# A change to a kernel

A Trainium2 kernel in raw Bass. Each change is traced through the code before it is run; then its result is given, and at the end why.

## The inputs

The reference program's inputs, by name, type and shape:

~~~text
x: float32 [4, 512, 128]
ctx_1024: float32 [4, 32, 128]
L0_xattn_Wq: float32 [128, 128]
L0_xattn_Wk: float32 [128, 128]
L0_xattn_Wv: float32 [128, 128]
L0_xattn_gru_wih: float32 [384, 128]
L0_xattn_gru_whh: float32 [384, 128]
L0_xattn_gru_bih: float32 [384]
L0_xattn_gru_bhh: float32 [384]
L0_xattn_slot_norm_w: float32 [128]
L0_xattn_input_norm_w: float32 [128]
L0_ffn_Wg: float32 [128, 8]
L0_ffn_W1: float32 [8, 128, 512]
L0_ffn_W2: float32 [8, 512, 128]
~~~

## The kernel

This version passes the check below. Parts that the changes do not touch are left out, as marked.

~~~python
import concourse.bass as bass
from concourse import mybir
from contextlib import ExitStack
def slot_attention_and_switch_ffn(
    nc: bass.Bass,
    x: bass.AP,
    ctx_in: bass.AP,
    Wq: bass.AP,
    Wk: bass.AP,
    Wv: bass.AP,
    wih: bass.AP,
    whh: bass.AP,
    bih: bass.AP,
    bhh: bass.AP,
    slot_w: bass.AP,
    input_w: bass.AP,
    Wg: bass.AP,
    W1: bass.AP,
    W2: bass.AP,
    out: bass.AP,
):
    f32 = mybir.dt.float32
    f32r = mybir.dt.float32r
    bf16 = mybir.dt.bfloat16
    ALU = mybir.AluOpType
    ACT = mybir.ActivationFunctionType
    AX = mybir.AxisListType.X
    P = 128
    B, N, D = x.shape
    M = ctx_in.shape[1]
    G3 = wih.shape[0]
    E = Wg.shape[1]
    H = W1.shape[2]
    CAP = N // E
    NG = 2
    BG = B // NG
    C = N // P
    CG = BG * C
    J = H // P
    NP = E // 2
    KG = BG * M
    NH = N // 2
    HS = [(hf, i) for hf in range(2) for i in range(BG)]
    SQ = 32
    NB = NH // SQ
    ITERS = 3
    HALVES = ITERS * NG
    EPS_RMS = 1e-6
    EPS_ATT = 1e-6
    EPS_LN = 1e-5
    SCALE = float(D) ** -0.5
    STEPS = NG * NP
    DROPPED = 1024.0
    ctx = ExitStack()
    with ctx:
        def sb(name, shape, dt=f32):
            return ctx.enter_context(nc.sbuf_tensor(name, shape, dt))
        def sem(name):
            return ctx.enter_context(nc.semaphore(name))
        def sems(name, n):
            return [sem(f"{name}{i}") for i in range(n)]
# ... lines 62 to 75 left out
        whhT = sb("whhT", [P, G3])
        PnT = sb("PnT", [P, B * M])
        kvT = sb("kvT", [P, 2, B * M])
        Msc = sb("Msc", [P, B * M])
        VW = [sb(f"VW{g}", [P, G3]) for g in range(NG)]
# ... lines 81 to 86 left out
        fold = sb("fold", [P, P])
# ... lines 88 to 100 left out
        mse = [sb(f"mse{g}", [P, NB]) for g in range(NG)]
        rho = [sb(f"rho{g}", [P, NB]) for g in range(NG)]
        rhoT = [sb(f"rhoT{g}", [P, NH]) for g in range(NG)]
        sc = [sb(f"sc{g}", [P, NH]) for g in range(NG)]
        smax = [sb(f"smax{g}", [P, 1]) for g in range(NG)]
        nmax = [sb(f"nmax{g}", [P, 1]) for g in range(NG)]
        omax = [sb(f"omax{g}", [KG, 1]) for g in range(NG)]
        esum = [sb(f"esum{g}", [P, 1]) for g in range(NG)]
        einv = [sb(f"einv{g}", [P, 1]) for g in range(NG)]
# ... lines 110 to 113 left out
        msT = attn
# ... lines 115 to 144 left out
        y_rows = nc.dram_tensor("y_rows", [BG * E * CAP, D], f32)
# ... lines 146 to 155 left out
        ps = ctx.enter_context(nc.psum_tensor("ps", [P, 8, N], f32))
        bank = [ps[:, i, :] for i in range(8)]
        gate_bank = [ps[:, 2 * i:2 * i + 2, :] for i in range(BG)]
        RV = [a[:, :, 0:NH] for a in gate_bank]
        HV = [a[:, :, NH:N] for a in gate_bank]
        ZV = [ps[:, 2 * (BG + i):2 * (BG + i) + 2, 0:NH] for i in range(BG)]
        sc_ps, ms_ps = bank[4][:, NH:N], bank[5][:, NH:N]
        sum_ps, den_ps = bank[6][:, NH:NH + 1], bank[7][:, NH:N]
        acc_bank = [bank[4], bank[5]]
        back2_bank = [bank[4], bank[5], bank[0], bank[1]]
        choice_bank = [bank[6], bank[0]]
        row_bank = [bank[4], bank[5]]
        disp_bank = [bank[6], bank[7], bank[0], bank[1]]
        x_bank = [bank[6], bank[7]]
        norm_bank = [ps[:, 6, :], ps[:, 7, :], ps[:, 6, :], None]
        late_x_bank = [bank[4], bank[5]]
        last_ZV = [ps[:, 4:6, NH:N], ps[:, 4:6, 0:NH]]
        vw_bank = [bank[2], bank[3]]
        hid_bank = [bank[6], bank[7]]
        y_bank = [bank[2], bank[3]]
        back_bank = [bank[0], bank[1], bank[2], bank[3]]
        x_in = sems("x_in", B)
        ctx_in_s, wkv_in, wq_in, wih_in, whh_in = (sem(n) for n in ("ctx_ld", "wkv_ld", "wq_ld", "wih_ld", "whh_ld"))
        norms_in, bias_in, wg_in = sem("norms_ld"), sem("bias_ld"), sem("wg_ld")
        w1_in, w2_in = sem("w1_ld"), sem("w2_ld")
        out_done = sem("out_done")
        ysb, y_put, idx, y_zero = (sem(n) for n in ("ysb", "y_put", "idx", "y_zero"))
        y_got = sems("y_got", BG)
        pool_set, dve_set, fold_set = (sem(n) for n in ("pool_set", "dve_set", "fold_set"))
        xstat, xmv, xrstd, xnorm, xnT, hinit, xTp, xTc = (
            sem(n) for n in ("xstat", "xmv", "xrstd", "xnorm", "xnT", "hinit", "xTp", "xTc"))
        cssq, crho, cnorm, wtr, wtr_c, kv_p, kv_c, m_p, m_c, vw_p, vw_c, hb_set = (
            sem(n) for n in ("cssq", "crho", "cnorm", "wtr", "wtr_c", "kv_p", "kv_c", "m_p", "m_c", "vw_p", "vw_c", "hb_set"))
        names = ["h_ready", "sq", "ms", "msT", "mse", "rho", "rhoT", "smax", "nmax", "exp", "einv",
                 "den", "denT", "denc", "deni", "rdT", "attn", "omax", "fmx", "fold",
                 "rh", "xn", "zp", "tr", "hn", "hb", "q", "tz", "zh", "n", "c"]
        S = [{k: sem(f"{k}_{'AB'[g]}") for k in names} for g in range(NG)]
        x2T, x2P, x2st, x2mv, x2rs, x2nm, x2ln, x2c, xhi, xlv = (
            sem(n) for n in ("x2T", "x2P", "x2st", "x2mv", "x2rs", "x2nm", "x2ln", "x2c", "xhi", "xlv"))
        lgP, lmx, dl, gl, lx, ls, gt, fi, fm, mk, posP, pl = (
# ... lines 196 to 200 left out
        def batch(g, i):
            return BG * g + i
        def update_bank(g, i, t):
            return last_ZV[i] if (g, t) == (NG - 1, ITERS - 1) else ZV[i]
        def halves(a):
            return a.rearrange("p (f n) -> p f n", f=2)
        @block.sync
        def _(sp):
            def load_x(b):
                sp.dma_start(x_tok[:, b * C:(b + 1) * C, :],
                             x[b].rearrange("(c p) d -> p c d", p=P)).then_inc(x_in[b], 16)
# ... lines 212 to 234 left out
        def _(pool):
# ... lines 236 to 257 left out
            nc.gpsimd.tensor_scalar(rho_c[:, :], ssq[:, :], 1.0 / D, EPS_RMS, ALU.mult, ALU.add).then_inc(crho, 1)
            pool.wait_ge(crho, 1)
            nc.gpsimd.tensor_tensor(rho_c[:, :], rho_c[:, :], mhalf[:, 0:1], ALU.pow).then_inc(crho, 1)
            def x_rstd(b):
                cs = slice(b * C, (b + 1) * C)
                pool.wait_ge(xmv, (b + 1) * C)
                nc.gpsimd.tensor_scalar(rstd[:, cs], mv[:, cs, 1], 1.0, EPS_LN, ALU.mult, ALU.add).then_inc(xrstd, 1)
                pool.wait_ge(xrstd, 2 * b + 1)
                nc.gpsimd.tensor_tensor(rstd[:, cs], rstd[:, cs], mhalf[:, 0:C], ALU.pow).then_inc(xrstd, 1)
            x_rstd(0)
            x_rstd(1)
            def rho_step(g, t):
                s = S[g]
                pool.wait_ge(s["msT"], t + 1)
                nc.gpsimd.tensor_scalar(mse[g][:, :], msT[g][:, :].rearrange("p (j q) -> p j q", q=SQ)[:, :, 0],
                                        1.0, EPS_RMS, ALU.mult, ALU.add).then_inc(s["mse"], 1)
                pool.wait_ge(s["mse"], t + 1)
                nc.gpsimd.tensor_tensor(rho[g][:, :], mse[g][:, :], mhalf[:, 0:NB], ALU.pow).then_inc(s["rho"], 1)
            def x2_rstd(b):
                cs = slice(b * C, (b + 1) * C)
                pool.wait_ge(x2mv, (b + 1) * C)
                nc.gpsimd.tensor_scalar(rstd[:, cs], mv[:, cs, 1], 1.0, EPS_LN, ALU.mult, ALU.add).then_inc(x2rs, 1)
                pool.wait_ge(x2rs, 2 * b + 1)
                nc.gpsimd.tensor_tensor(rstd[:, cs], rstd[:, cs], mhalf[:, 0:C], ALU.pow).then_inc(x2rs, 1)
            x_rstd(2)
# ... lines 283 to 286 left out
                rho_step(og, ot)
            for b in range(B):
                x2_rstd(b)
            nc.gpsimd.memset(y_tok[:, :, :], 0.0).then_inc(y_zero, 1)
            def fetch_rows(b):
                for n in range(b * C, (b + 1) * C):
                    nc.gpsimd.indirect_dma_start(
                        out=y_tok[:, n, :], out_offset=None, in_=y_rows.ap(),
                        in_offset=bass.IndirectOffsetOnAxis(ap=row_of[:, n:n + 1], axis=0),
                        bounds_check=BG * E * CAP - 1, oob_is_err=False).then_inc(y_got[b], 16)
            pool.wait_ge(y_zero, 1)
            pool.wait_ge(idx, BG)
            pool.wait_ge(y_put, 16 * NP)
            fetch_rows(0)
            fetch_rows(1)
        @block.scalar
        def _(act):
# ... lines 304 to 310 left out
            def x_out(b):
                act.wait_ge(xTp, b + 1)
                nc.scalar.activation(xT[:, b, :], x_bank[b][:, :], ACT.Copy).then_inc(xTc, 1)
# ... lines 314 to 319 left out
            nc.scalar.activation(whhT[:, 0:2 * D], bank[1][:, 0:2 * D], ACT.Copy, scale=0.5)
            nc.scalar.activation(whhT[:, 2 * D:G3], bank[1][:, 2 * D:G3], ACT.Copy, scale=0.25).then_inc(wtr_c, 1)
            nc.scalar.activation(cols[:, 0:6], bank[1][:, G3:G3 + 6], ACT.Copy).then_inc(wtr_c, 1)
            act.wait_ge(kv_p, 1)
            nc.scalar.activation(kvT[:, :, :], bank[0][:, 0:2 * B * M].rearrange("p (a m) -> p a m", a=2),
                                 ACT.Copy).then_inc(kv_c, 1)
            def square(g, i, t):
                s, b = S[g], batch(g, i)
                act.wait_ge(s["h_ready"], BG * t + i + 1)
                nc.scalar.activation(h2[:, b, :], h[:, b, :], ACT.Square, scale=0.5).then_inc(s["sq"], 1)
            def first_slots(b):
                act.wait_ge(xnT, b + 1)
                if b < 3:
                    nc.scalar.activation(h[:, b, :], norm_bank[b], ACT.Copy, scale=2.0).then_inc(S[b // BG]["h_ready"], 1)
                else:
                    nc.scalar.activation(halves(h[:, b, :]), ZV[0], ACT.Copy, scale=2.0).then_inc(S[b // BG]["h_ready"], 1)
            def vw_out(g):
                act.wait_ge(vw_p, g + 1)
                nc.scalar.activation(VW[g][:, :], vw_bank[g][:, 0:G3], ACT.Copy).then_inc(vw_c, 1)
            def wih_out():
                act.wait_ge(wtr, 5)
                nc.scalar.activation(wihT[:, :], bank[2][:, 0:G3], ACT.Copy).then_inc(wtr_c, 1)
            def exps(g, t):
                s = S[g]
                act.wait_ge(s["nmax"], t + 1)
                nc.scalar.activation(ex[g][:, :], sc[g][:, :], ACT.Exp, bias=nmax[g][:, 0:1],
                                     accum_out=esum[g][:, 0:1]).then_inc(s["exp"], 1)
            def reset(g, i, t):
                s, b, k = S[g], batch(g, i), BG * t + i + 1
                act.wait_ge(s["rh"], k)
                nc.scalar.activation(halves(r_b[:, b, :]), RV[i], ACT.Tanh, bias=half_b[:, 0:1],
                                     scale=0.5).then_inc(s["tr"], 1)
            def bias_n(g, i, t):
                s, k = S[g], BG * t + i + 1
                act.wait_ge(s["hn"], k)
                nc.scalar.activation(HV[i], HV[i], ACT.Identity, bias=half_b[:, 2:3]).then_inc(s["hb"], 1)
            def update(g, i, t):
                s, b, k = S[g], batch(g, i), BG * t + BG - i
                act.wait_ge(s["zp"], k)
                nc.scalar.activation(halves(z_b[:, b, :]), update_bank(g, i, t), ACT.Tanh, bias=half_b[:, 1:2],
                                     scale=0.5).then_inc(s["tz"], 1)
            def candidate(g, i, t):
                s, b, k = S[g], batch(g, i), BG * t + i + 1
                act.wait_ge(s["xn"], k)
                nc.scalar.activation(halves(n_b[:, b, :]), HV[i], ACT.Tanh, bias=cols[:, 2:3]).then_inc(s["n"], 1)
            def x2_out(b):
                cs = slice(b * C, (b + 1) * C)
                act.wait_ge(x2P, b + 1)
                nc.scalar.activation(x2_tok[:, cs, :], back2_bank[b][:, :].rearrange("p (c d) -> p c d", d=D),
                                     ACT.Copy).then_inc(x2c, 1)
            def x2_norm(b):
                act.wait_ge(x2nm, b + 1)
                for c in range(b * C, (b + 1) * C):
                    nc.scalar.activation(xln[:, c, :], x2_tok[:, c, :], ACT.Identity, bias=nmr[:, c:c + 1],
                                         scale=rstd[:, c:c + 1]).then_inc(x2ln, 1)
            def x_high(b):
                cs = slice(b * C, (b + 1) * C)
                act.wait_ge(x2ln, (b + 1) * C)
                nc.scalar.activation(x_hi[:, cs, :], xln[:, cs, :], ACT.Copy).then_inc(xhi, 1)
            def gate_exp(g):
                cs = slice(g * CG, (g + 1) * CG)
                act.wait_ge(gl, g + 1)
                nc.scalar.activation(lex[:, cs, :], lg[:, cs, :], ACT.Exp).then_inc(lx, 1)
            def dispatched_out(b):
                act.wait_ge(xeP, b + 1)
                nc.scalar.activation(xe[:, :, b, :], disp_bank[b][:, :].rearrange("p (e c) -> p e c", c=CAP),
                                     ACT.Copy).then_inc(xeC, 1)
            def rows_out(b):
                act.wait_ge(srP, b - BG + 1)
                nc.scalar.activation(srow[:, b, :], row_bank[b % BG][:, :], ACT.Copy).then_inc(srC, 1)
            def gelu_table():
                act.wait_ge(dve_set, 3)
                nc.scalar.activation(gelu_one[:, :], mhalf[:, 0:1], ACT.Gelu_apprx_tanh)
# ... lines 393 to 396 left out
            square(0, 1, 0)
            vw_out(0)
            vw_out(1)
            act.wait_ge(hb_set, 3)
            bias_n(0, 0, 0)
            first_slots(2)
            bias_n(0, 1, 0)
            exps(0, 0)
            square(1, 0, 0)
            first_slots(3)
            square(1, 1, 0)
            for half in range(HALVES - 1):
                t, g = divmod(half, NG)
                ot, og = divmod(half + 1, NG)
# ... lines 411 to 421 left out
                bias_n(og, 1, ot)
            t, g = ITERS - 1, NG - 1
            x2_out(0)
            x2_out(1)
            reset(g, 0, t)
            reset(g, 1, t)
            update(g, 1, t)
            x2_norm(0)
            x_high(0)
            update(g, 0, t)
            x2_norm(1)
            x_high(1)
            dispatched_out(0)
            gate_exp(0)
            gelu_table()
            dispatched_out(1)
            def gelu(s):
                if s == 1:
                    act.wait_ge(S[0]["h_ready"], BG * (ITERS + 1))
                if s >= 2:
                    act.wait_ge(yP, s - 1)
                for e in range(2):
                    act.wait_ge(hidP, 2 * s + e + 1)
                    nc.scalar.activation(hid[s % 2][:, e, :, :],
                                         hid_bank[e][:, :].rearrange("p (j s) -> p j s", j=J),
                                         ACT.Gelu_apprx_tanh).then_inc(hidC, 1)
            def y_out(s):
                act.wait_ge(yP, s + 1)
                nc.scalar.activation(y_sb[:, s, :, :],
                                     y_bank[s % 2][:, 0:BG * D].rearrange("p (b d) -> p b d", d=D),
                                     ACT.Copy).then_inc(ysb, 1)
            def y_high(s):
                act.wait_ge(yP, s + 1)
                if s >= NP + 2:
                    act.wait_ge(accP, s - NP - 1)
                nc.scalar.activation(y_hi[:, s % 2, 0:BG, :],
                                     y_bank[s % 2][:, 0:BG * D].rearrange("p (b d) -> p b d", d=D),
                                     ACT.Copy).then_inc(yh, 1)
            def summed_out(b):
                act.wait_ge(accD, b - BG + 1)
                nc.scalar.activation(oT[:, b, :], acc_bank[b % BG][:, :], ACT.Copy).then_inc(oTs, 1)
            gelu(0)
            candidate(g, 0, t)
            candidate(g, 1, t)
            gelu(1)
            y_out(0)
            x2_out(2)
            x2_out(3)
            x2_norm(2)
# ... lines 471 to 497 left out
        def _(dve):
# ... lines 499 to 507 left out
            def x_stats(b):
                dve.wait_ge(x_in[b], 16)
                for c in range(b * C, (b + 1) * C):
                    v.bn_stats(stats[:, c, :], x_tok[:, c, :]).then_inc(xstat, 1)
                for c in range(b * C, (b + 1) * C):
                    dve.wait_ge(xstat, c + 1)
                    v.bn_aggr(mv[:, c, :], stats[:, c, :]).then_inc(xmv, 1)
            def x_norm(b):
                dve.wait_ge(xrstd, 2 * b + 2)
                for c in range(b * C, (b + 1) * C):
                    v.tensor_scalar(xn_tok[:, c, :], x_tok[:, c, :], mv[:, c, 0:1], rstd[:, c:c + 1],
                                    ALU.subtract, ALU.mult).then_inc(xnorm, 1)
# ... lines 520 to 530 left out
            dve.wait_ge(m_p, 1)
            v.tensor_scalar(Msc[:, :], bank[3][:, 0:B * M], cols[:, 6:7], 0.5 * SCALE, ALU.mult, ALU.mult).then_inc(m_c, 1)
            v.tensor_copy(Wg_c[:, :], bank[3][:, 256:256 + E]).then_inc(m_c, 1)
            def squares(g, t):
                dve.wait_ge(S[g]["ms"], t + 1)
                v.transpose(msT[g][:, :], ms_ps).then_inc(S[g]["msT"], 1)
            def spread_rho(g, t):
                s = S[g]
                dve.wait_ge(s["rho"], t + 1)
                v.transpose(rhoT[g][:, :].rearrange("p (j q) -> p j q", q=SQ),
                            rho[g][:, :].unsqueeze(2).broadcast_to([P, NB, SQ])).then_inc(s["rhoT"], 1)
            def scaled_scores(g, t):
                s = S[g]
                dve.wait_ge(s["rhoT"], t + 1)
                if g == 1:
                    dve.wait_ge(S[0]["tz"], BG * (t + 1))
                elif t > 0:
                    dve.wait_ge(S[1]["tz"], BG * t)
                v.tensor_tensor_reduce(out=sc[g][:, :], in0=sc_ps, in1=rhoT[g][:, :], scale=1.0,
                                       scalar=-3.0e38, op0=ALU.mult, op1=ALU.max,
                                       accum_out=smax[g][:, 0:1]).then_inc(s["smax"], 1)
            def maxima(g, t):
                s = S[g]
                dve.wait_ge(s["smax"], t + 1)
                v.tensor_scalar(omax[g][:, :], smax[g][KG:P, :], -1.0, None, ALU.mult).then_inc(s["omax"], 1)
                dve.wait_ge(s["omax"], t + 1)
                v.scalar_tensor_tensor(out=nmax[g][0:KG, :], in0=smax[g][0:KG, :], scalar=-1.0, in1=omax[g][:, :],
                                       op0=ALU.mult, op1=ALU.min).then_inc(s["fmx"], 1)
                dve.wait_ge(s["fmx"], t + 1)
                v.tensor_copy(nmax[g][KG:P, :], nmax[g][0:KG, :]).then_inc(s["nmax"], 1)
            def softmax_scale(g, t):
                s = S[g]
                dve.wait_ge(s["fold"], t + 1)
                v.reciprocal(einv[g][:, :], sum_ps).then_inc(s["einv"], 1)
            def inv_denominators(g, t):
                s = S[g]
                dve.wait_ge(s["den"], t + 1)
                v.transpose(msT[g][:, :], den_ps).then_inc(s["denT"], 1)
                dve.wait_ge(s["denT"], t + 1)
                v.tensor_scalar(denc[g][:, :], msT[g][:, :].rearrange("p (j q) -> p j q", q=SQ)[:, :, 0],
                                EPS_ATT, None, ALU.add).then_inc(s["denc"], 1)
                dve.wait_ge(s["denc"], t + 1)
                v.reciprocal(deni[g][:, :], denc[g][:, :]).then_inc(s["deni"], 1)
            def spread_inv(g, t):
                s = S[g]
                dve.wait_ge(s["deni"], t + 1)
                v.transpose(rhoT[g][:, :].rearrange("p (j q) -> p j q", q=SQ),
                            deni[g][:, :].unsqueeze(2).broadcast_to([P, NB, SQ])).then_inc(s["rdT"], 1)
            def attention(g, t):
                s = S[g]
                dve.wait_ge(s["rdT"], t + 1)
                v.scalar_tensor_tensor(out=attn[g][:, :], in0=ex[g][:, :], scalar=einv[g][:, 0:1],
                                       in1=rhoT[g][:, :], op0=ALU.mult, op1=ALU.mult).then_inc(s["attn"], 1)
            def reset_hn(g, i, t):
                s, b, k = S[g], batch(g, i), BG * t + i + 1
                dve.wait_ge(s["tr"], k)
                dve.wait_ge(s["hb"], k)
                v.scalar_tensor_tensor(out=HV[i], in0=halves(r_b[:, b, :]), scalar=1.0, in1=HV[i],
                                       op0=ALU.add, op1=ALU.mult).then_inc(s["q"], 1)
            def kept_slots(g, i, t):
                s, b, k = S[g], batch(g, i), BG * t + i + 1
                dve.wait_ge(s["tz"], BG * t + BG - i)
                v.scalar_tensor_tensor(out=d_b[:, b, :], in0=z_b[:, b, :], scalar=1.0, in1=h[:, b, :],
                                       op0=ALU.add, op1=ALU.mult).then_inc(s["zh"], 1)
            def weigh_n(g, i, t):
                s, b, k = S[g], batch(g, i), BG * t + i + 1
                dve.wait_ge(s["tz"], BG * t + BG - i)
                dve.wait_ge(s["n"], k)
                v.scalar_tensor_tensor(out=n_b[:, b, :], in0=z_b[:, b, :], scalar=-1.0, in1=n_b[:, b, :],
                                       op0=ALU.add, op1=ALU.mult).then_inc(s["c"], 1)
            def new_slots(g, i, t):
                s, b, k = S[g], batch(g, i), BG * t + i + 1
                dve.wait_ge(s["c"], k)
                dve.wait_ge(s["zh"], BG * t + BG - i)
                v.scalar_tensor_tensor(out=h[:, b, :], in0=d_b[:, b, :], scalar=0.5, in1=n_b[:, b, :],
                                       op0=ALU.mult, op1=ALU.subtract).then_inc(s["h_ready"], 1)
            def final_x(b):
                g, i = b // BG, b % BG
                dve.wait_ge(xTc if b < BG else xTp, b + 1)
                dve.wait_ge(S[g]["h_ready"], BG * ITERS + i + 1)
                v.scalar_tensor_tensor(out=xT[:, b, :], in0=h[:, b, :], scalar=0.5,
                                       in1=xT[:, b, :] if b < BG else late_x_bank[b - BG][:, :],
                                       op0=ALU.mult, op1=ALU.add).then_inc(x2T, 1)
            def half_biases():
                dve.wait_ge(wtr_c, 3)
                v.tensor_tensor(half_b[:, 0:2], cols[:, 0:2], cols[:, 3:5], ALU.add).then_inc(hb_set, 1)
                dve.wait_ge(hb_set, 1)
                v.tensor_scalar(half_b[:, 0:2], half_b[:, 0:2], 0.5, None, ALU.mult).then_inc(hb_set, 1)
                v.tensor_scalar(half_b[:, 2:3], cols[:, 5:6], 0.5, None, ALU.mult).then_inc(hb_set, 1)
            def x2_stats(b):
                dve.wait_ge(x2c, b + 1)
                for c in range(b * C, (b + 1) * C):
                    v.bn_stats(stats[:, c, :], x2_tok[:, c, :]).then_inc(x2st, 1)
                for c in range(b * C, (b + 1) * C):
                    dve.wait_ge(x2st, c + 1)
                    v.bn_aggr(mv[:, c, :], stats[:, c, :]).then_inc(x2mv, 1)
            def x2_shift(b):
                cs = slice(b * C, (b + 1) * C)
                dve.wait_ge(x2rs, 2 * b + 2)
                v.scalar_tensor_tensor(out=nmr[:, cs], in0=mv[:, cs, 0], scalar=-1.0, in1=rstd[:, cs],
                                       op0=ALU.mult, op1=ALU.mult).then_inc(x2nm, 1)
            def x_low(b):
                cs = slice(b * C, (b + 1) * C)
                dve.wait_ge(xhi, b + 1)
                v.tensor_tensor(x_lo[:, cs, :], xln[:, cs, :], x_hi[:, cs, :].bitcast(f32),
                                ALU.subtract).then_inc(xlv, 1)
            def wide(a, cs):
                return a[:, cs].unsqueeze(2).broadcast_to([P, cs.stop - cs.start, E])
            def choices(g):
                return choice_bank[g][:, 0:CG * E].rearrange("p (c e) -> p c e", e=E)
            def choose(g):
                cs = slice(g * CG, (g + 1) * CG)
                dve.wait_ge(lgP, BG * (g + 1))
                v.reduce_max(lmax[:, cs], choices(g), AX).then_inc(lmx, 1)
                dve.wait_ge(lmx, g + 1)
                v.tensor_tensor(lg[:, cs, :], choices(g), wide(lmax, cs), ALU.subtract).then_inc(dl, 1)
                dve.wait_ge(dl, g + 1)
                v.scalar_tensor_tensor(out=first[:, cs, :], in0=lg[:, cs, :], scalar=0.0, in1=rev[:, :, :],
                                       op0=ALU.is_ge, op1=ALU.mult).then_inc(fi, 1)
                dve.wait_ge(fi, g + 1)
                v.reduce_max(fmax[:, cs], first[:, cs, :], AX).then_inc(fm, 1)
                dve.wait_ge(fm, g + 1)
                v.tensor_tensor(mask[:, cs, :], first[:, cs, :], wide(fmax, cs), ALU.is_equal).then_inc(mk, 1)
            def place(g):
                cs = slice(g * CG, (g + 1) * CG)
                dve.wait_ge(posP, g + 1)
                v.tensor_tensor(mpos[:, cs, :], choices(g), mask[:, cs, :], ALU.mult).then_inc(pl, 1)
                dve.wait_ge(pl, 6 * g + 1)
                v.reduce_sum(posr[:, cs], mpos[:, cs, :], AX).then_inc(pl, 1)
                dve.wait_ge(pl, 6 * g + 2)
                v.tensor_scalar(over[:, cs], posr[:, cs], float(CAP), DROPPED, ALU.is_ge, ALU.mult).then_inc(pl, 1)
                v.scalar_tensor_tensor(out=slot0[:, cs], in0=fmax[:, cs], scalar=-float(CAP), in1=posr[:, cs],
                                       op0=ALU.mult, op1=ALU.add).then_inc(pl, 1)
                dve.wait_ge(pl, 6 * g + 4)
                v.scalar_tensor_tensor(out=slot[:, cs], in0=slot0[:, cs], scalar=float(CAP * E), in1=over[:, cs],
                                       op0=ALU.add, op1=ALU.add).then_inc(pl, 1)
                dve.wait_ge(pl, 6 * g + 5)
                v.tensor_copy(slot_r[:, cs], slot[:, cs]).then_inc(pl, 1)
            def dispatch_hot(b):
                if b >= 2:
                    dve.wait_ge(xeP, b - 1)
                for c in range(C):
                    v.tensor_scalar(disp[:, b % 2, c, :], slot_iota[:, :], slot[:, b * C + c:b * C + c + 1], None,
                                    ALU.is_equal).then_inc(dsp, 1)
            def scale_logits(g):
                cs = slice(g * CG, (g + 1) * CG)
                dve.wait_ge(x2rs, 2 * BG * (g + 1))
                v.tensor_tensor(lg[:, cs, :], lg[:, cs, :], wide(rstd, cs), ALU.mult).then_inc(gl, 1)
            def gates(g):
                cs = slice(g * CG, (g + 1) * CG)
                dve.wait_ge(lx, g + 1)
                v.reduce_sum(lsum[:, cs], lex[:, cs, :], AX).then_inc(ls, 1)
                dve.wait_ge(ls, g + 1)
                v.reciprocal(gate[:, cs], lsum[:, cs]).then_inc(gt, 1)
# ... lines 685 to 719 left out
                attention(og, ot)
                if t + 1 < ITERS:
                    squares(g, t + 1)
            t, g = ITERS - 1, NG - 1
            x2_stats(0)
            choose(0)
            x2_stats(1)
            x2_shift(0)
            place(0)
            dispatch_hot(0)
            x2_shift(1)
            x_low(0)
            dispatch_hot(1)
            scale_logits(0)
            x_low(1)
# ... lines 735 to 745 left out
            def combine_hot(s):
                g, k = divmod(s, NP)
                if k >= 2:
                    dve.wait_ge(accP, k - 1)
                for b in range(BG * g, BG * (g + 1)):
                    dve.wait_ge(srC, b - BG + 1)
                    v.tensor_scalar(comb[s % 2][:, b, :], srow[:, b, :], pair_iota[:, k:k + 1], None,
                                    ALU.is_equal).then_inc(cmb, 1)
            def y_low(s):
                dve.wait_ge(yh, s - NP + 1)
                if s >= NP + 2:
                    dve.wait_ge(accP, s - NP - 1)
                v.tensor_tensor(y_lo[:, s % 2, 0:BG, :],
                                y_bank[s % 2][:, 0:BG * D].rearrange("p (b d) -> p b d", d=D),
                                y_hi[:, s % 2, 0:BG, :].bitcast(f32), ALU.subtract).then_inc(yl, 1)
            def source_rows(i):
                cs = slice(i * C, (i + 1) * C)
                dve.wait_ge(pl, 5)
                v.tensor_scalar(row_of[:, cs], slot[:, cs], float(i * E * CAP), None, ALU.add).then_inc(idx, 1)
            def gated_rows(b):
                dve.wait_ge(y_got[b], 16 * C)
                for n in range(b * C, (b + 1) * C):
                    c = n - b * C
                    v.scalar_tensor_tensor(out=res[:, b, c * D:(c + 1) * D], in0=y_tok[:, n, :],
                                           scalar=gate[:, n:n + 1], in1=x2_tok[:, n, :],
                                           op0=ALU.mult, op1=ALU.add).then_inc(fin, 1)
            def gated_out(b):
                dve.wait_ge(backP, b - BG + 1)
                for c in range(C):
                    n = b * C + c
                    v.scalar_tensor_tensor(out=res[:, b, c * D:(c + 1) * D], in0=back_bank[b][:, c * D:(c + 1) * D],
                                           scalar=gate[:, n:n + 1], in1=x2_tok[:, n, :],
                                           op0=ALU.mult, op1=ALU.add).then_inc(fin, 1)
# ... lines 779 to 811 left out
        def _(pe):
            mm = nc.tensor.matmul
            tr = nc.tensor.transpose
            def keep_clock(n, to=2):
                for _ in range(n):
                    mm(bank[to][:, 0:N], ones_b[:, :], ones_b[:, 0:1].broadcast_to([P, N]), start=True, stop=True)
# ... lines 818 to 820 left out
            def x_T(b):
                pe.wait_ge(x_in[b], 16)
                if b == 2:
                    pe.wait_ge(S[1]["tz"], BG * ITERS)
                to = x_bank[b] if b < 2 else late_x_bank[b - 2]
                for c in range(C):
                    last = tr(to[:, c * P:(c + 1) * P], x_tok[:, b * C + c, :], ident[:, :])
                last.then_inc(xTp, 1)
            def norm_T(b):
                if b < 2:
                    pe.wait_ge(xTc, b + 1)
                if b == 2:
                    pe.wait_ge(S[0]["h_ready"], 1)
                if b == 3:
                    pe.wait_ge(S[0]["smax"], 1)
                pe.wait_ge(xnorm, (b + 1) * C)
                for c in range(C):
                    to = norm_bank[b][:, c * P:(c + 1) * P] if b < 3 else ZV[0][:, c // 2, c % 2 * P:(c % 2 + 1) * P]
                    last = tr(to, xn_tok[:, b * C + c, :], ident[:, :])
                last.then_inc(xnT, 1)
# ... lines 841 to 860 left out
            mm(bank[0][:, 0:B * M], WkvT[:, 0, :], PnT[:, :], start=True, stop=True)
            mm(bank[0][:, B * M:2 * B * M], WkvT[:, 1, :], PnT[:, :], start=True, stop=True).then_inc(kv_p, 1)
            pe.wait_ge(wih_in, 16)
            for a in range(3):
# ... lines 865 to 870 left out
            mm(bank[3][:, 0:B * M], Wq_t[:, :], kvT[:, 0, :], start=True, stop=True)
            mm(bank[3][:, 256:256 + E], center[:, :], Wg_t[:, :], start=True, stop=True).then_inc(m_p, 1)
            norm_T(0)
            def v_wih(g):
                if g == 0:
                    pe.wait_ge(wtr_c, 4)
                if g == 1:
                    pe.wait_ge(m_c, 4)
                for hf, i in HS:
                    b, p = batch(g, i), hf * KG + i * M
                    last = mm(vw_bank[g][p:p + M, 0:G3], kvT[:, 1, b * M:(b + 1) * M], wihT[:, :],
                              start=True, stop=True)
                last.then_inc(vw_p, 1)
            def scores(g, t):
                s = S[g]
                pe.wait_ge(s["h_ready"], BG * (t + 1))
                if t == 0 and g == 1:
                    pe.wait_ge(S[0]["smax"], 1)
                for hf, i in HS:
                    b, p = batch(g, i), hf * KG + i * M
                    mm(sc_ps[p:p + M, :], Msc[:, b * M:(b + 1) * M], h[:, b, hf * NH:(hf + 1) * NH],
                       start=True, stop=True)
            def mean_squares(g, t):
                s = S[g]
                pe.wait_ge(s["sq"], BG * (t + 1))
                if t == 0 and g == 1:
                    pe.wait_ge(S[0]["msT"], 1)
                for hf, i in HS:
                    b, p = batch(g, i), hf * KG + i * M
                    last = mm(ms_ps[p:p + M, :], mean_w[:, :], h2[:, b, hf * NH:(hf + 1) * NH],
                              start=True, stop=True)
                last.then_inc(s["ms"], 1)
            def exp_sums(g, t):
                s = S[g]
                pe.wait_ge(s["exp"], t + 1)
                if t == 0 and g == 0:
                    pe.wait_ge(S[1]["h_ready"], 1)
                mm(sum_ps, fold[:, :], esum[g][:, 0:1], start=(g, t) == (NG - 1, ITERS - 1), stop=True,
                   skip_group_check=True).then_inc(s["fold"], 1)
            def denominators(g, t):
                s = S[g]
                pe.wait_ge(s["einv"], t + 1)
                for k in range(P // M):
                    rows = slice(k * M, (k + 1) * M)
                    last = mm(den_ps[rows, :], einv[g][rows, 0:1].broadcast_to([M, M]), ex[g][rows, :],
                              start=(g, t) == (NG - 1, ITERS - 1), stop=True, skip_group_check=True)
                last.then_inc(s["den"], 1)
            def gate_free(g, i, t):
                if g == 1:
                    pe.wait_ge(S[0]["n"], BG * t + i + 1)
                elif t > 0:
                    pe.wait_ge(S[1]["n"], BG * (t - 1) + i + 1)
            def slots_r(g, i, t):
                s, b = S[g], batch(g, i)
                gate_free(g, i, t)
                pe.wait_ge(s["h_ready"], BG * t + i + 1)
                for hf in range(2):
                    mm(RV[i][:, hf, :], whhT[:, 0:P], h[:, b, hf * NH:(hf + 1) * NH], start=True, stop=False,
                       skip_group_check=True)
            def slots_n(g, i, t):
                s, b = S[g], batch(g, i)
                for hf in range(2):
                    last = mm(HV[i][:, hf, :], whhT[:, 2 * P:3 * P], h[:, b, hf * NH:(hf + 1) * NH], start=False,
                              stop=False, skip_group_check=True)
                last.then_inc(s["hn"], 1)
            def slots_z(g, i, t, parts=(0, 1)):
                s, b = S[g], batch(g, i)
                if i == 0:
                    if g == 0:
                        pe.wait_ge(S[1]["msT"], t + 1)
                    elif t + 1 < ITERS:
                        pe.wait_ge(S[0]["msT"], t + 2)
                elif g == 1:
                    pe.wait_ge(S[0]["tz"], BG * t + 1)
                elif t > 0:
                    pe.wait_ge(S[1]["tz"], BG * (t - 1) + 1)
                else:
                    pe.wait_ge(S[1]["h_ready"], 1)
                for hf in parts:
                    mm(ZV[i][:, hf, :], whhT[:, P:2 * P], h[:, b, hf * NH:(hf + 1) * NH], start=True, stop=False,
                       skip_group_check=True)
            def attn_gate(g, i, gate, to):
                b = batch(g, i)
                for hf in range(2):
                    p = hf * KG + i * M
                    last = mm(to[:, hf, :], VW[g][p:p + M, gate * P:(gate + 1) * P], attn[g][p:p + M, :],
                              start=False, stop=True, skip_group_check=True)
                return last
            def attn_r(g, t):
                pe.wait_ge(S[g]["attn"], t + 1)
                pe.wait_ge(S[g]["hb"], BG * (t + 1))
                for i in range(BG):
                    attn_gate(g, i, 0, RV[i]).then_inc(S[g]["rh"], 1)
            def attn_z(g, t):
                for i in reversed(range(BG)):
                    attn_gate(g, i, 1, ZV[i]).then_inc(S[g]["zp"], 1)
            def last_update(i):
                g, t, b = NG - 1, ITERS - 1, batch(NG - 1, i)
                if i == 1:
                    pe.wait_ge(x2c, BG)
                else:
                    pe.wait_ge(S[g]["tz"], BG * t + 1)
                for hf in range(2):
                    mm(last_ZV[i][:, hf, :], whhT[:, P:2 * P], h[:, b, hf * NH:(hf + 1) * NH], start=True, stop=False,
                       skip_group_check=True)
                attn_gate(g, i, 1, last_ZV[i]).then_inc(S[g]["zp"], 1)
            def attn_n(g, t):
                pe.wait_ge(S[g]["q"], BG * (t + 1))
                for i in range(BG):
                    attn_gate(g, i, 2, HV[i]).then_inc(S[g]["xn"], 1)
            def x2_back(b):
                pe.wait_ge(x2T, b + 1)
                for c in range(C):
                    last = tr(back2_bank[b][:, c * P:(c + 1) * P], xT[:, b, c * P:(c + 1) * P], ident[:, :])
                last.then_inc(x2P, 1)
            def logits(b):
                g, i = divmod(b, BG)
                if g == 0:
                    pe.wait_ge(S[1]["einv"], ITERS)
                else:
                    pe.wait_ge(x2c, BG + 1)
                for c in range(C):
                    last = mm(choice_bank[g][:, (i * C + c) * E:(i * C + c + 1) * E], xT[:, b, c * P:(c + 1) * P],
                              Wg_c[:, :], start=True, stop=True)
                last.then_inc(lgP, 1)
            def positions(g):
                pe.wait_ge(mk, g + 1)
                to = choice_bank[g][:, 0:CG * E].rearrange("p (b c) -> p b c", b=BG)
                of = mask[:, g * CG:(g + 1) * CG, :].rearrange("p (b c) e -> p b (c e)", b=BG)
                for k in range(1, C):
                    mm(to[:, :, k * E:C * E], ones_b[:, :], of[:, :, 0:(C - k) * E], start=(k == 1),
                       stop=False, skip_group_check=True)
                mm(to, tri[:, :], of, start=False, stop=True, skip_group_check=True).then_inc(posP, 1)
            def slot_rows(b):
                g = b // BG
                pe.wait_ge(pl, 6 * g + 6)
                pe.wait_ge(x2c, BG)
                for c in range(C):
                    last = mm(row_bank[b % BG][:, c * P:(c + 1) * P],
                              slot_r[:, b * C + c:b * C + c + 1].broadcast_to([P, P]),
                              ident_r[:, :], start=True, stop=True)
                last.then_inc(srP, 1)
            def dispatch(b):
                if b >= BG:
                    pe.wait_ge(x2c, B)
                for part in (x_hi, x_lo):
                    pe.wait_ge(xhi if part is x_hi else xlv, b + 1)
                    for c in range(C):
                        if part is x_hi:
                            pe.wait_ge(dsp, b * C + c + 1)
                        last = mm(disp_bank[b][:, :], part[:, b * C + c, :], disp[:, b % 2, c, :],
                                  start=(c == 0 and part is x_hi), stop=(c == C - 1 and part is x_lo))
                last.then_inc(xeP, 1)
# ... lines 1024 to 1030 left out
            slots_n(0, 0, 0)
            norm_T(2)
            pe.wait_ge(vw_c, NG)
            slots_r(0, 1, 0)
            slots_n(0, 1, 0)
            pe.wait_ge(fold_set, 4)
            slots_z(0, 1, 0, (0,))
            exp_sums(0, 0)
            slots_z(0, 1, 0, (1,))
            denominators(0, 0)
            norm_T(3)
            scores(1, 0)
            mean_squares(1, 0)
            for half in range(HALVES - 1):
                t, g = divmod(half, NG)
                ot, og = divmod(half + 1, NG)
                attn_r(g, t)
                slots_z(g, 0, t)
                attn_z(g, t)
                attn_n(g, t)
                if (og, ot) != (NG - 1, ITERS - 1):
                    slots_z(og, 1, ot)
                slots_r(og, 0, ot)
                slots_r(og, 1, ot)
                exp_sums(og, ot)
                slots_n(og, 0, ot)
# ... lines 1057 to 1069 left out
            last_update(0)
            pe.wait_ge(S[g]["denT"], ITERS)
            keep_clock(3, to=7)
            dispatch(0)
            dispatch(1)
            def up(s):
                g, k = divmod(s, NP)
                for e in range(2):
                    ex_ = 2 * k + e
                    n = 2 * s + e
                    if n >= 2:
                        pe.wait_ge(hidC, n - 1)
                    rhs = xe[:, ex_, BG * g:BG * (g + 1), :].rearrange("p b c -> p (b c)")
                    for j in range(J):
                        last = mm(hid_bank[e][:, j * BG * CAP:(j + 1) * BG * CAP],
                                  W1_t[:, ex_, j * P:(j + 1) * P], rhs, start=True, stop=True)
                    last.then_inc(hidP, 1)
# ... lines 1087 to 1102 left out
            def combine(s):
                g, k = divmod(s, NP)
                pe.wait_ge(yl, k + 1)
                for i in range(BG):
                    pe.wait_ge(cmb, BG * k + i + 1)
                    for part in (y_hi, y_lo):
                        last = mm(acc_bank[i][:, :], part[:, s % 2, i, :], comb[s % 2][:, BG * g + i, :],
                                  start=(k == 0 and part is y_hi), stop=(k == NP - 1 and part is y_lo))
                    if k == NP - 1:
                        last.then_inc(accD, 1)
                    elif i == BG - 1:
                        last.then_inc(accP, 1)
            def back(b):
                if b == B - 1:
                    pe.wait_ge(oTv, 1)
                else:
                    pe.wait_ge(oTs, b - BG + 1)
                for c in range(C):
                    last = tr(back_bank[b][:, c * P:(c + 1) * P], oT[:, b, c * P:(c + 1) * P], ident[:, :])
                last.then_inc(backP, 1)
            pe.wait_ge(w1_in, 16)
            pe.wait_ge(w2_in, 16)
            pe.wait_ge(xeC, BG)
            up(0)
            attn_n(g, t)
            up(1)
            x_T(2)
            x_T(3)
            down(0)
            x2_back(2)
            x2_back(3)
# ... lines 1134 to 1160 left out
_INS = ["x", "ctx_1024", "L0_xattn_Wq", "L0_xattn_Wk", "L0_xattn_Wv", "L0_xattn_gru_wih", "L0_xattn_gru_whh",
        "L0_xattn_gru_bih", "L0_xattn_gru_bhh", "L0_xattn_slot_norm_w", "L0_xattn_input_norm_w",
        "L0_ffn_Wg", "L0_ffn_W1", "L0_ffn_W2"]
def kernel(**inputs):
# ... lines 1165 to 1170 left out
    for name in _INS:
        a = _np.ascontiguousarray(inputs[name])
        arrays[f"in_{name}_dram"] = a
        args.append(nc.dram_tensor(f"in_{name}_dram", a.shape, _mybir.dt.from_np(a.dtype), kind="ExternalInput").ap())
    shape = tuple(inputs["x"].shape)
    args.append(nc.dram_tensor("out_0_dram", shape, _mybir.dt.float32, kind="ExternalOutput").ap())
# ... lines 1177 to 1180 left out
~~~

## The check

Each version is built for the chip and then run in the instruction-level simulator with its race detector on. The run must end, and the outputs must be finite and agree with the reference within bounds. A version can fail by a data race, a semaphore race, a deadlock, NaN or inf, wrong values, a read of memory that it has not written, or a refusal by the build. The simulator fills memory that was never written with NaN and refuses most reads of bytes that still belong to an earlier tile. The race detector takes semaphore waits and drains, with what follows from them, as order. Queue order serves between TensorE's matmuls and transposes, except in the row-tile case below; on another engine it does not order a compute instruction's write after an earlier compute instruction's read, whatever the distance. It also counts as data races, when nothing orders them, two engines on one PSUM bank and 32-partition quadrant, reads included; two matmuls from different row tiles of one tiling mode into one bank and quadrant; and two Pool instructions in which different Q7 cores both read or both write the same 16 partitions, the cores being counted from each operand's start partition. A wait on an engine's compute instruction covers its earlier compute instructions. Most reads of SBUF or PSUM bytes last written under another tensor's name are refused, padding included.

## Change 1, to the kernel above

~~~diff
--- before.py
+++ after.py
@@ -169,7 +169,7 @@
         x_bank = [bank[6], bank[7]]
         norm_bank = [ps[:, 6, :], ps[:, 7, :], ps[:, 6, :], None]
         late_x_bank = [bank[4], bank[5]]
-        last_ZV = [ps[:, 4:6, NH:N], ps[:, 4:6, 0:NH]]
+        last_ZV = [a.rearrange("p (f n) -> p f n", f=2) for a in (bank[4], bank[5])]
         vw_bank = [bank[2], bank[3]]
         hid_bank = [bank[6], bank[7]]
         y_bank = [bank[2], bank[3]]
@@ -180,13 +180,13 @@
         w1_in, w2_in = sem("w1_ld"), sem("w2_ld")
         out_done = sem("out_done")
         ysb, y_put, idx, y_zero = (sem(n) for n in ("ysb", "y_put", "idx", "y_zero"))
-        y_got = sems("y_got", BG)
+        y_got = sems("y_got", CG)
         pool_set, dve_set, fold_set = (sem(n) for n in ("pool_set", "dve_set", "fold_set"))
         xstat, xmv, xrstd, xnorm, xnT, hinit, xTp, xTc = (
             sem(n) for n in ("xstat", "xmv", "xrstd", "xnorm", "xnT", "hinit", "xTp", "xTc"))
         cssq, crho, cnorm, wtr, wtr_c, kv_p, kv_c, m_p, m_c, vw_p, vw_c, hb_set = (
             sem(n) for n in ("cssq", "crho", "cnorm", "wtr", "wtr_c", "kv_p", "kv_c", "m_p", "m_c", "vw_p", "vw_c", "hb_set"))
-        names = ["h_ready", "sq", "ms", "msT", "mse", "rho", "rhoT", "smax", "nmax", "exp", "einv",
+        names = ["h_ready", "sq", "scP", "ms", "msT", "mse", "rho", "rhoT", "smax", "nmax", "exp", "einv",
                  "den", "denT", "denc", "deni", "rdT", "attn", "omax", "fmx", "fold",
                  "rh", "xn", "zp", "tr", "hn", "hb", "q", "tz", "zh", "n", "c"]
         S = [{k: sem(f"{k}_{'AB'[g]}") for k in names} for g in range(NG)]
@@ -290,10 +290,12 @@
             nc.gpsimd.memset(y_tok[:, :, :], 0.0).then_inc(y_zero, 1)
             def fetch_rows(b):
                 for n in range(b * C, (b + 1) * C):
+                    if n >= 2:
+                        pool.wait_ge(y_got[n - 2], 16)
                     nc.gpsimd.indirect_dma_start(
                         out=y_tok[:, n, :], out_offset=None, in_=y_rows.ap(),
                         in_offset=bass.IndirectOffsetOnAxis(ap=row_of[:, n:n + 1], axis=0),
-                        bounds_check=BG * E * CAP - 1, oob_is_err=False).then_inc(y_got[b], 16)
+                        bounds_check=BG * E * CAP - 1, oob_is_err=False).then_inc(y_got[n], 16)
             pool.wait_ge(y_zero, 1)
             pool.wait_ge(idx, BG)
             pool.wait_ge(y_put, 16 * NP)
@@ -356,6 +358,8 @@
             def update(g, i, t):
                 s, b, k = S[g], batch(g, i), BG * t + BG - i
                 act.wait_ge(s["zp"], k)
+                if (g, i, t) == (0, 0, 0):
+                    act.wait_ge(S[1]["scP"], 1)
                 nc.scalar.activation(halves(z_b[:, b, :]), update_bank(g, i, t), ACT.Tanh, bias=half_b[:, 1:2],
                                      scale=0.5).then_inc(s["tz"], 1)
             def candidate(g, i, t):
@@ -400,8 +404,8 @@
             act.wait_ge(hb_set, 3)
             bias_n(0, 0, 0)
             first_slots(2)
+            exps(0, 0)
             bias_n(0, 1, 0)
-            exps(0, 0)
             square(1, 0, 0)
             first_slots(3)
             square(1, 1, 0)
@@ -425,16 +429,16 @@
             x2_out(1)
             reset(g, 0, t)
             reset(g, 1, t)
-            update(g, 1, t)
             x2_norm(0)
             x_high(0)
-            update(g, 0, t)
+            update(g, 1, t)
             x2_norm(1)
             x_high(1)
             dispatched_out(0)
             gate_exp(0)
             gelu_table()
             dispatched_out(1)
+            update(g, 0, t)
             def gelu(s):
                 if s == 1:
                     act.wait_ge(S[0]["h_ready"], BG * (ITERS + 1))
@@ -460,8 +464,8 @@
             def summed_out(b):
                 act.wait_ge(accD, b - BG + 1)
                 nc.scalar.activation(oT[:, b, :], acc_bank[b % BG][:, :], ACT.Copy).then_inc(oTs, 1)
+            candidate(g, 0, t)
             gelu(0)
-            candidate(g, 0, t)
             candidate(g, 1, t)
             gelu(1)
             y_out(0)
@@ -542,6 +546,7 @@
             def scaled_scores(g, t):
                 s = S[g]
                 dve.wait_ge(s["rhoT"], t + 1)
+                dve.wait_ge(s["scP"], t + 1)
                 if g == 1:
                     dve.wait_ge(S[0]["tz"], BG * (t + 1))
                 elif t > 0:
@@ -617,13 +622,17 @@
                 dve.wait_ge(hb_set, 1)
                 v.tensor_scalar(half_b[:, 0:2], half_b[:, 0:2], 0.5, None, ALU.mult).then_inc(hb_set, 1)
                 v.tensor_scalar(half_b[:, 2:3], cols[:, 5:6], 0.5, None, ALU.mult).then_inc(hb_set, 1)
-            def x2_stats(b):
+            def x2_sums(b):
                 dve.wait_ge(x2c, b + 1)
                 for c in range(b * C, (b + 1) * C):
                     v.bn_stats(stats[:, c, :], x2_tok[:, c, :]).then_inc(x2st, 1)
+            def x2_moments(b):
                 for c in range(b * C, (b + 1) * C):
                     dve.wait_ge(x2st, c + 1)
                     v.bn_aggr(mv[:, c, :], stats[:, c, :]).then_inc(x2mv, 1)
+            def x2_stats(b):
+                x2_sums(b)
+                x2_moments(b)
             def x2_shift(b):
                 cs = slice(b * C, (b + 1) * C)
                 dve.wait_ge(x2rs, 2 * b + 2)
@@ -723,8 +732,9 @@
             t, g = ITERS - 1, NG - 1
             x2_stats(0)
             choose(0)
-            x2_stats(1)
+            x2_sums(1)
             x2_shift(0)
+            x2_moments(1)
             place(0)
             dispatch_hot(0)
             x2_shift(1)
@@ -763,9 +773,9 @@
                 dve.wait_ge(pl, 5)
                 v.tensor_scalar(row_of[:, cs], slot[:, cs], float(i * E * CAP), None, ALU.add).then_inc(idx, 1)
             def gated_rows(b):
-                dve.wait_ge(y_got[b], 16 * C)
                 for n in range(b * C, (b + 1) * C):
                     c = n - b * C
+                    dve.wait_ge(y_got[n], 16)
                     v.scalar_tensor_tensor(out=res[:, b, c * D:(c + 1) * D], in0=y_tok[:, n, :],
                                            scalar=gate[:, n:n + 1], in1=x2_tok[:, n, :],
                                            op0=ALU.mult, op1=ALU.add).then_inc(fin, 1)
@@ -888,8 +898,9 @@
                     pe.wait_ge(S[0]["smax"], 1)
                 for hf, i in HS:
                     b, p = batch(g, i), hf * KG + i * M
-                    mm(sc_ps[p:p + M, :], Msc[:, b * M:(b + 1) * M], h[:, b, hf * NH:(hf + 1) * NH],
-                       start=True, stop=True)
+                    last = mm(sc_ps[p:p + M, :], Msc[:, b * M:(b + 1) * M], h[:, b, hf * NH:(hf + 1) * NH],
+                              start=True, stop=True)
+                last.then_inc(s["scP"], 1)
             def mean_squares(g, t):
                 s = S[g]
                 pe.wait_ge(s["sq"], BG * (t + 1))
@@ -905,7 +916,7 @@
                 pe.wait_ge(s["exp"], t + 1)
                 if t == 0 and g == 0:
                     pe.wait_ge(S[1]["h_ready"], 1)
-                mm(sum_ps, fold[:, :], esum[g][:, 0:1], start=(g, t) == (NG - 1, ITERS - 1), stop=True,
+                mm(sum_ps, fold[:, :], esum[g][:, 0:1], start=(g, t) in ((0, 0), (NG - 1, ITERS - 1)), stop=True,
                    skip_group_check=True).then_inc(s["fold"], 1)
             def denominators(g, t):
                 s = S[g]
@@ -966,12 +977,9 @@
                     attn_gate(g, i, 1, ZV[i]).then_inc(S[g]["zp"], 1)
             def last_update(i):
                 g, t, b = NG - 1, ITERS - 1, batch(NG - 1, i)
-                if i == 1:
-                    pe.wait_ge(x2c, BG)
-                else:
-                    pe.wait_ge(S[g]["tz"], BG * t + 1)
+                pe.wait_ge(x2c, i + 1)
                 for hf in range(2):
-                    mm(last_ZV[i][:, hf, :], whhT[:, P:2 * P], h[:, b, hf * NH:(hf + 1) * NH], start=True, stop=False,
+                    mm(last_ZV[i][:, hf, :], whhT[:, P:2 * P], h[:, b, hf * NH:(hf + 1) * NH], start=(hf == 0), stop=False,
                        skip_group_check=True)
                 attn_gate(g, i, 1, last_ZV[i]).then_inc(S[g]["zp"], 1)
             def attn_n(g, t):
@@ -1034,12 +1042,11 @@
             slots_r(0, 1, 0)
             slots_n(0, 1, 0)
             pe.wait_ge(fold_set, 4)
+            slots_z(0, 1, 0, (1,))
+            exp_sums(0, 0)
+            norm_T(3)
+            denominators(0, 0)
             slots_z(0, 1, 0, (0,))
-            exp_sums(0, 0)
-            slots_z(0, 1, 0, (1,))
-            denominators(0, 0)
-            norm_T(3)
-            scores(1, 0)
             mean_squares(1, 0)
             for half in range(HALVES - 1):
                 t, g = divmod(half, NG)
@@ -1047,6 +1054,8 @@
                 attn_r(g, t)
                 slots_z(g, 0, t)
                 attn_z(g, t)
+                if half == 0:
+                    scores(1, 0)
                 attn_n(g, t)
                 if (og, ot) != (NG - 1, ITERS - 1):
                     slots_z(og, 1, ot)
@@ -1122,9 +1131,9 @@
                 last.then_inc(backP, 1)
             pe.wait_ge(w1_in, 16)
             pe.wait_ge(w2_in, 16)
+            attn_n(g, t)
             pe.wait_ge(xeC, BG)
             up(0)
-            attn_n(g, t)
             up(1)
             x_T(2)
             x_T(3)
~~~

### Trace

1. Hunks in order.
- `last_ZV`: i=0 becomes all of bank 4, i=1 all of bank 5, halves side by side.
- `y_got`: CG semaphores; `fetch_rows` and `gated_rows` use one per chunk.
- New semaphore `scP`, raised by `scores`, awaited in `scaled_scores` and `update(0,0,0)`.
- ACT order: `exps(0,0)` before `bias_n(0,1,0)`; both last `update`s later; `candidate(g,0,t)` before `gelu(0)`.
- DVE: `x2_stats` split; `x2_shift(0)` between `x2_sums(1)` and `x2_moments(1)`.
- `exp_sums`: start also at (0,0), bank 6.
- `last_update`: waits `x2c >= i+1`, start only for hf 0.
- PE prologue reordered (banks 4 to 7); `scores(1,0)` moved into half 0 after `attn_z`.
- `attn_n(g,t)` moved before the `xeC` wait.

2. Sizes. Eight fp32 banks of N columns give N=512, NH=256, C=4. Four `back2_bank` entries give B=4, BG=2, CG=8. `p = hf*KG + i*M` covering 128 gives M=32, KG=64. ZV[0] is banks 4,5 columns 0:256; ZV[1] is banks 6,7 columns 0:256. `sc_ps` is bank 4, `ms_ps` bank 5, `sum_ps` bank 6, `den_ps` bank 7, all from column 256.

3. `y_got`. n runs 0..7 over `fetch_rows(0)`, `(1)`: eight semaphores suffice. Gather n waits for gather n-2, and `gated_rows` waits `y_got[n] >= 16`, one DMA each. The count grows by 6+2. Each wait has a single increment that meets it.

4. Prologue written-bits, bank 6. The Trainium skill, "PSUM — Partial Sum Buffer", states that a start matmul clears the bits of the whole bank over its quadrants, and a matmul without start overwrites where the bit is clear. New order: `slots_z(0,1,0,(1,))` starts bank 7; `exp_sums(0,0)` starts bank 6; `denominators(0,0)` (no start) finds column 256 onward of bank 7 clear and overwrites; `slots_z(0,1,0,(0,))` starts bank 6 again, columns 0:256, so `attn_z` accumulates correctly. Values hold.

5. Does that last bank 6 write collide with DVE `reciprocal(einv, sum_ps)`? `denominators` waits `einv >= 1` earlier on the PE queue, so the read is complete. The bank 6 write of `exp_sums(0,0)` still waits `S[1]["h_ready"] >= 1`, the ACT copy out of `norm_bank[2]`. The bank 7 write follows the same wait in `slots_z`, which covers `first_slots(1)`.

6. Prologue deadlock? `exps(0,0)` needs `nmax`, from `scores(0,0)`, issued in left-out lines before `norm_T(2)`. `norm_T(3)` waits `S[0]["smax"]` and writes banks 4,5; DVE's reads of `sc_ps` and `ms_ps` are done. `mean_squares(1,0)` waits `S[1]["sq"] >= 2`, which follows `first_slots(3)`, the ACT read of ZV[0]. No cycle appears.

7. Moved `scores(1,0)`, bank 4 columns 256:512, issued after `slots_z(0,0,0)` and `attn_z(0,0)`. Its start clears bits of ZV[0] half 0 only after that group finished. `update(0,0,0)` reads banks 4,5 and now waits `scP >= 1`, so it follows the write. `update(0,1,0)` reads banks 6,7. `scaled_scores(1,0)` waits `scP >= 1` and `S[0]["tz"] >= 2`. `scores` waits `S[1]["h_ready"] >= 2`, met in the prologue. Engines are ordered here.

8. Row tiles at that point. `attn_z` ends with i=0: hf 0 uses row tile p=0 into bank 4, hf 1 uses p=64 into bank 5. `scores` uses full K=128 with 32-column tiles, a different tiling mode, so queue order serves. This closes.

9. `attn_gate` with the new `last_ZV`. It loops `p = hf * KG + i * M` and issues `mm(to[:, hf, :], VW[g][p:p + M, ...], attn[g][p:p + M, :], start=False, ...)`. Both operands span 32 partitions from p, so the row tile is p; the output spans all 128 partitions. For `last_update(1)`: hf 0 has p=32, hf 1 has p=96. Before the change `last_ZV[i][:, hf, :]` indexed `ps[:, 4:6, ...]`, so hf 0 went to bank 4 and hf 1 to bank 5. After it, `last_ZV[1]` is bank 5 rearranged: hf 0 is columns 0:256, hf 1 columns 256:512 of bank 5.

10. Is anything between the two matmuls? The loop holds no wait, and `.then_inc(S[g]["zp"], 1)` hangs only on the second. Two matmuls of one tiling mode (K=32, 128 output partitions), row tiles 32 and 96, write bank 5 on all four quadrants back to back. The check counts exactly this as a data race, and the PSUM page says different row tiles cannot access one bank at once and software must synchronise them. `last_update(0)` repeats it in bank 4 with row tiles 0 and 64, and that call is printed. `RV[i]`, `HV[i]` and `ZV[i]` keep their halves in two banks, which is why the loop was safe before. This race is present on every schedule.

11. Values in `last_update`. Start at hf 0 clears the bank; hf 1 overwrites on clear bits; `attn_gate` adds onto set bits. The arithmetic is right. The waits: `x2c >= 2` for bank 5 (`back2_bank[1]`), `x2c >= 1` for bank 4; both cover the ACT copy out. `x_T(2)` still waits `S[1]["tz"] >= 6`.

12. Tail order on ACT. `update(1,1,2)` waits `zp >= 5`, `update(1,0,2)` waits `zp >= 6` after `dispatched_out(1)`; `last_update(0)` precedes `dispatch(0)` on PE, so it is met. `dispatch(0)` needs `xhi >= 1`, and `x_high(0)` now precedes `update(1,1,2)`. `candidate(1,0,2)` needs `attn_n`, now ahead of `xeC >= 2`; it waits `S[1]["q"] >= 6` from DVE. The DVE position of those `reset_hn` calls is left out, as are `down` and `kernel`.

13. DVE split. `x2_shift(0)` waits `x2rs >= 2` from Pool, which needs `x2mv >= 4` from `x2_stats(0)`; `x2_moments(1)` keeps its `x2st` waits. Columns of `mv` for b=0 and b=1 are disjoint, so nothing overlaps.

14. Weighing. The prologue, `scP` and `y_got` changes close on quoted waits, and no printed line deadlocks before the final half. The first certain fault is in `last_update`, where `attn_gate` sends two row tiles into one bank with no wait. The forecast is a data race reported on bank 5 or bank 4.

Verdict before the run: it fails with a data race (chance of passing: 6 in 100).

### Result

The version failed with a data race.

~~~text
PsumBankConflict: PSUM bank conflict (core 0): PE WRITE(ps) and the earlier PE WRITE(ps) both use PSUM bank 5, partitions 0-31, and nothing orders them: the earlier instruction is PE instruction #286 and engine PE is only synchronized with PE instructions through #271. PSUM collision: two Tensor Engine matmuls from different row tiles (stationary operands at SBUF partitions 32 and 96, tiling mode 32x128) write the same PSUM bank quadrant (partitions 0-127 and 0-127) without ordering. The PE array runs different row tiles of one tiling mode concurrently; on trn2 this is NRT error 1004 (PSUM_COLLISION) at 4 or more fp32 columns per matmul and silently wrong sums at 1-2 columns.
Prior Instruction I-1476 :  PE Matmult out=[dt.float32@ps_set+2560:[[4096, 128], [1, 256]]] in=[dt.float32@attn1_set+8192:[[256, 32], [1, 256]], dt.float32@VW1_set+12416:[[384, 32], [1, 128]]] start_tensor_calc=False stop_tensor_calc=True tile_size=(32, 128) tile_position=(32, 0) 
Current Instruction I-1477 :  PE Matmult out=[dt.float32@ps_set+2816:[[4096, 128], [1, 256]]] in=[dt.float32@attn1_set+24576:[[256, 32], [1, 256]], dt.float32@VW1_set+36992:[[384, 32], [1, 128]]] start_tensor_calc=False stop_tensor_calc=True tile_size=(32, 128) tile_position=(96, 0)  update:S[zp_B]++1
~~~

## Trying a fix

Steps 9 and 10 found it. I-1476 and I-1477 are the `attn_gate` pair of `last_update(1)`, row tiles 32 and 96; offsets 2560 and 2816 both lie in bank 5. The new `last_ZV` set it off. `last_update(0)` needs the same wait between its halves in bank 4.

~~~diff
--- before.py
+++ after.py
@@ -180,4 +180,5 @@
         w1_in, w2_in = sem("w1_ld"), sem("w2_ld")
         out_done = sem("out_done")
+        z_half = sem("z_half")
         ysb, y_put, idx, y_zero = (sem(n) for n in ("ysb", "y_put", "idx", "y_zero"))
         y_got = sems("y_got", CG)
@@ -982,5 +983,12 @@
                     mm(last_ZV[i][:, hf, :], whhT[:, P:2 * P], h[:, b, hf * NH:(hf + 1) * NH], start=(hf == 0), stop=False,
                        skip_group_check=True)
-                attn_gate(g, i, 1, last_ZV[i]).then_inc(S[g]["zp"], 1)
+                for hf in range(2):
+                    p = hf * KG + i * M
+                    last = mm(last_ZV[i][:, hf, :], VW[g][p:p + M, P:2 * P], attn[g][p:p + M, :],
+                              start=False, stop=True, skip_group_check=True)
+                    if hf == 0:
+                        last.then_inc(z_half, 1)
+                        pe.wait_ge(z_half, BG - i)
+                last.then_inc(S[g]["zp"], 1)
             def attn_n(g, t):
                 pe.wait_ge(S[g]["q"], BG * (t + 1))
~~~

The first gate matmul of each batch raises `z_half` on completion and PE waits for 1, then 2, before the second row tile writes the bank. `zp` keeps its counts 5 and 6, and each new wait follows its own increment, so no cycle arises. The bank layout and the `x2c` waits stay. One more semaphore is used. The main risk is a second fault in the reordered tail, whose DVE lines and `down` are partly left out. Chance of passing: 77 in 100.

The patched version passed the check.

The run confirms that the two waits on `z_half` order both batches' row tiles, and that the tail feared in the forecast holds. The wait counts 1 and 2 need `last_update(1)` to come before `last_update(0)`. The call of `last_update(1)` is left out, but `update` waits for `zp` 5 at i=1 and 6 at i=0, which fits that order. The patched version was not run on a chip. The patch cures the fault. It gives up the overlap of the two gate matmuls in each `last_update`. The run tested all hunks together, so none is proven alone. Placing the halves in two banks would also serve, with other waits and `start` flags.

## Why change 1 failed

The rule is that two row tiles of one tiling mode may not write one bank and quadrant without a semaphore wait or a drain that orders them; queue order does not serve there. It comes from the check and from the Trainium skill, "PSUM — Partial Sum Buffer". Before the change `ps[:, 4:6, ...]` kept the two halves in two banks.

A chip would be harmed too (not run): the page reports error 1004 from four fp32 columns per matmul, and these write 256.

The trace in hindsight. The forecast before the first run was right, and steps 9 and 10 decided it. The result settles step 14's "bank 5 or bank 4": bank 5 came first, from `last_update(1)`, whose call is left out. The failing run did not reach the bank 4 pair of `last_update(0)`; the patched version orders that pair too. Step 6 (position of `scores(0,0)`) and step 12 (`reset_hn`) rested on left-out lines. The patched version ran to the end with these parts of the change in place and no further fault was reported.

To carry over. When a PSUM view is re-laid so that two halves share one bank, list the row tile of every matmul that writes through that view. Two row tiles of one tiling mode need separate banks or separate quadrants of one bank, or else a semaphore wait or a drain that orders them.
